# A change to a kernel

A Trainium2 kernel in raw Bass. Each change is traced through the code before it is run; then its result is given, and at the end why.

## The kernel

This version passes the check below. Parts that the changes do not touch are left out, as marked.

~~~python
from contextlib import ExitStack
import numpy as np
import concourse.bass as bass
from concourse import mybir
F32 = mybir.dt.float32
F32R = mybir.dt.float32r
U8 = mybir.dt.uint8
ALU = mybir.AluOpType
ACT = mybir.ActivationFunctionType
AX = mybir.AxisListType.X
D = 128
NB = 2
S = 256
SC = 512
T = NB * S
C = NB * SC
TT = T // 128
HD = 8
NH = 16
E0, I0 = 64, 64
G0, TG0, K0 = 8, 4, 6
NP = E0 // 2
KQ = 64
HP = NH // 2
E1, H1, K1 = 8, 512, 2
HC = H1 // 128
NEG = -1.0e30
IDENT = [("ident", D)]
FRONT = [("xT", T), ("WkvT", 2 * D), ("WqT", D)]
LOCAL = [("conv", 4), ("blocks", D), ("heads", NH), ("x_tok", T), ("WpT", D)]
CROSS = [("ctxT", C), ("KsT_w", D), ("QsT_w", D), ("Vs_w", D), ("QcT_w", D), ("KcT_w", D), ("Vc_w", D),
         ("gate_w", 2 * D), ("cols", 5)]
ROUTE = [("gw", E0), ("reset8", TT * G0), ("reset64", TT * E0), ("rw", E1)]
HEADS = [("wo", NH * KQ), ("causal", 128), ("half", 2)]
MASKED = [("Kr_w", 4 * D), ("Qr_w", 4 * D), ("V_w", D), ("O_w", D), ("qb", 4), ("kb", 4), ("sel", 5)]
PACKS = {"ident": IDENT, "front": FRONT, "local": LOCAL, "cross": CROSS, "route": ROUTE, "heads": HEADS, "masked": MASKED}
ROWS = [("bp", D), ("bvs", D), ("bvc", D), ("gbias", E0), ("bv", D), ("bo", D)]
SEL_LO_Q, SEL_LO_K, SEL_MASK, SEL_MAX, SEL_MAXES = range(5)
REPS = 3
HROWS = 32
ROW_MAX, ROW_MASK = REPS * HD, REPS * HD + 1
VW = HD + 1
def width(pack):
    return sum(n for _, n in pack)
def build(nc, packs, rows, bproj, maskin, pairs_w, heads_w, up_w, down_w, out):
    with ExitStack() as ctx:
# ... lines 47 to 53 left out
        def sb(name, shape, dt=F32, stack=ctx):
            return stack.enter_context(nc.sbuf_tensor(name, shape, dt))
        def sem(name):
            return ctx.enter_context(nc.semaphore(name))
        psum = ctx.enter_context(nc.psum_tensor("psum", [128, 8, 512], F32))
        pk = {n: sb("pk_" + n, [128, width(p)]) for n, p in PACKS.items() if n not in ("front", "local", "cross")}
        rowb = sb("rowb", [128, width(ROWS)])
        bpj = sb("bpj", [E1, D])
        maskb = sb("maskb", [128, C], U8)
        x_tok = sb("x_tok", [128, TT, D])
        res = sb("res", [128, TT, D])
        stats = sb("stats", [128, TT, 6])
        mv = sb("mv", [128, TT, 2])
        vare = sb("vare", [128, TT])
        rstd = sb("rstd", [128, TT])
        mhalf = sb("minus_half", [128, TT])
        one1 = sb("one", [128, 1])
        unused = sb("table_load_output", [128, 1])
        xT = sb("xT_f32", [128, T])
        xh = sb("xh", [128, T], F32R)
        xl = sb("xl", [128, T], F32R)
        identr = sb("identr", [128, 128], F32R)
        causr = sb("causr", [128, 128], F32R)
        KX = sb("k4_packed", [128, 4, C], F32R)
        Vf = sb("v4_packed", [128, C // 128 * NH * VW + HROWS - VW])
# ... lines 79 to 105 left out
        def place(n):
            o = 0
            for name, w in PACKS[n]:
                at[name] = pk[n][:, o:o + w]
                o += w
# ... lines 111 to 116 left out
        ident = at["ident"]
# ... lines 118 to 120 left out
        s_var = sem("variance")
        s_rstd = sem("rstd_powed")
        s_xn = sem("x_tile_normed")
        s_xT = sem("x_transposed")
        s_xh = sem("x_hi")
        s_xl = sem("x_lo")
        s_out = sem("output_stored")
        s_dve = sem("dve_step")
        s_pool = sem("pool_step")
        s_mh = sem("minus_half_set")
        block = ctx.enter_context(nc.Block())
        count = {"dve": 0, "pool": 0}
        def dstep(dve, ins):
            count["dve"] += 1
            ins.then_inc(s_dve, 1)
            dve.wait_ge(s_dve, count["dve"])
        def pstep(pool, ins):
            count["pool"] += 1
            ins.then_inc(s_pool, 1)
            pool.wait_ge(s_pool, count["pool"])
        def tiles(ap, n=TT):
            return ap.rearrange("p (t d) -> p t d", t=n)
        Y = tiles(psum[:, 7, :])
        def norm_vector(dve, n, zz=Y):
            dve.wait_ge(s_y, n + 1)
            for i in range(TT):
                ins = dve.bn_stats(stats[:, i, :], zz[:, i, :])
            dstep(dve, ins)
            for i in range(TT):
                ins = dve.bn_aggr(mv[:, i, :], stats[:, i, :])
            dstep(dve, ins)
            dve.tensor_scalar(vare[:], mv[:, :, 1], 1e-5, None, ALU.add).then_inc(s_var, 1)
            dve.wait_ge(s_rstd, n + 1)
            for i in range(TT):
                dve.tensor_scalar(x_tok[:, i, :], zz[:, i, :], mv[:, i, 0:1], rstd[:, i:i + 1],
                                  ALU.subtract, ALU.mult).then_inc(s_xn, 1)
        def norm_pool(pool, n):
            pool.wait_ge(s_var, n + 1)
            if n == 0:
                pool.wait_ge(s_mh, 1)
            pool.tensor_tensor(rstd[:], vare[:], mhalf[:], ALU.pow).then_inc(s_rstd, 1)
        def norm_tensor(pe, n):
            for i in range(TT):
                pe.wait_ge(s_xn, n * TT + i + 1)
                ins = pe.transpose(psum[:, 6, i * 128:i * 128 + 128], x_tok[:, i, :], ident)
            ins.then_inc(s_xT, 1)
        def norm_scalar(act, n):
            act.wait_ge(s_xT, n + 1)
            act.activation(xT[:] if n == 0 else xh[:], psum[:, 6, :], ACT.Copy).then_inc(s_xh, 1)
        def load_table(act, func):
            act.activation(unused[:], one1[:], func)
        def norm_lo(dve, n):
            dve.wait_ge(s_xh, n + 1)
            dve.tensor_tensor(xl[:], psum[:, 6, :], xh[:].bitcast(F32), ALU.subtract).then_inc(s_xl, 1)
        def residual_first(pe, r):
            pe.matmul(psum[:, 7, :], ident, r.rearrange("p t d -> p (t d)"), start=True, stop=False,
                      skip_group_check=True)
        def three(pe, out_, wh, wl, ah, al, start=True, stop=True, skip=False):
            pe.matmul(out_, wh, ah, start=start, stop=False, skip_group_check=skip)
            pe.matmul(out_, wl, ah, start=False, stop=False, skip_group_check=skip)
            return pe.matmul(out_, wh, al, start=False, stop=stop, skip_group_check=skip)
        def three_early(pe, n, out_, wh, wl):
            pe.wait_ge(s_xh, n + 1)
            pe.matmul(out_, wh, xh[:], start=True, stop=False)
            pe.matmul(out_, wl, xh[:], start=False, stop=False)
            pe.wait_ge(s_xl, n)
            return pe.matmul(out_, wh, xl[:], start=False, stop=True)
        kmin = sb("kmin", [128, TT, D], stack=early)
        kphi = sb("kphi", [128, TT, D], stack=early)
        qmin = sb("qmin", [128, T], stack=early)
        qphi = sb("qphi", [128, T], stack=early)
        v_one = sb("v_one", [128, TT, D + 1], stack=early)
# ... lines 193 to 219 left out
        def context_kq(pe, k):
            w, h = (at["KsT_w"], at["QsT_w"])[k // 2], k % 2
            if k == 0:
                pe.wait_ge(s_in["cross"], 16)
            if k >= 2:
                pe.wait_ge(s_cev, k - 1)
            pe.matmul(psum[:, 4 + k % 2, :], w, at["ctxT"][:, h * 512:h * 512 + 512],
                      start=True, stop=True).then_inc(s_cps, 1)
        def stage0_tensor(pe):
            pe.wait_ge(s_in["front"], 16)
            for a in range(2):
# ... lines 231 to 233 left out
                ins.then_inc(s_kv, 1)
            pe.matmul(psum[:, 0, :], at["WqT"], at["xT"], start=True, stop=True).then_inc(s_q, 1)
            pe.wait_ge(s_phi, 1)
            pe.wait_ge(s_v, 1)
# ... lines 238 to 276 left out
        def mask_rows(dve):
            sel = at["sel"]
            dve.wait_ge(s_in["mask"], 16)
            dve.wait_ge(s_in["masked"], 16)
            dstep(dve, dve.tensor_scalar(km[:], maskb[:], -NEG, NEG, ALU.mult, ALU.add))
            dve.tensor_scalar(kones[:], km[:], sel[:, SEL_MASK:SEL_MASK + 1], sel[:, SEL_MAXES:SEL_MAXES + 1],
                              ALU.mult, ALU.add).then_inc(s_mk, 1)
        def stage0_vector(dve):
            dve.wait_ge(s_kv, 1)
            dve.tensor_scalar(kmin[:], tiles(psum[:, 1, :]), 0.0, None, ALU.min).then_inc(s_km, 1)
            dve.wait_ge(s_ke, 1)
            dve.scalar_tensor_tensor(kphi[:], tiles(psum[:, 1, :]), 0.0, kmin[:], ALU.max, ALU.add).then_inc(s_phi, 1)
            dve.wait_ge(s_q, 1)
            dve.tensor_scalar(qmin[:], psum[:, 0, :], 0.0, None, ALU.min).then_inc(s_km, 1)
            dve.wait_ge(s_ke, 2)
            dve.scalar_tensor_tensor(qphi[:], psum[:, 0, :], 0.0, qmin[:], ALU.max, ALU.add).then_inc(s_phi, 1)
# ... lines 293 to 322 left out
        def stage0_scalar(act):
            act.wait_ge(s_km, 1)
            act.activation(kmin[:], kmin[:], ACT.Exp).then_inc(s_ke, 1)
            act.wait_ge(s_kv, 2)
            act.activation(v_one[:, :, 0:D], tiles(psum[:, 2, :]), ACT.Copy).then_inc(s_v, 1)
            act.wait_ge(s_km, 2)
            act.activation(qmin[:], qmin[:], ACT.Exp).then_inc(s_ke, 1)
            for k in range(4):
                act.wait_ge(s_cps, k + 1)
                act.activation((KsT, QsT)[k // 2][:, k % 2 * 512:k % 2 * 512 + 512], psum[:, 4 + k % 2, :],
                               ACT.Identity, bias=at["cols"][:, k // 2:k // 2 + 1]).then_inc(s_cev, 1)
            act.wait_ge(s_in["masked"], 16)
            for n in range(2):
                k4_scalar(act, n, (6, 3)[n])
            norm_scalar(act, 0)
        def stage0_pool(pool):
            pool.memset(mhalf[:], -0.5).then_inc(s_mh, 1)
            pool.memset(v_one[:, :, D:D + 1], 1.0).then_inc(s_vone, 1)
            pstep(pool, pool.memset(one1[:], 1.0))
            pool.wait_ge(s_in["ident"], 16)
            pool.tensor_tensor(identr[:], ident, one1[:].broadcast_to([128, 128]), ALU.mult).then_inc(s_ir, 1)
            pool.wait_ge(s_in["local"], 16)
            pool.wait_ge(s_in["rows"], 16)
            pool.tensor_tensor(res[:], tiles(at["x_tok"]),
                               at["bp"].rearrange("p (o d) -> p o d", o=1).broadcast_to([128, TT, D]),
                               ALU.add).then_inc(s_res, 1)
            pool.memset(Vx[:, :, :, HD:HD + 1], 1.0)
            pool.memset(Vf[:, C // 128 * NH * VW:], 0.0)
            pool.wait_ge(s_in["masked"], 16)
            norm_pool(pool, 0)
            for n in range(2):
                k4_pool(pool, n, 0)
                k4_pool(pool, n, 1)
# ... lines 356 to 369 left out
        def k4_tensor(pe, n, bank):
            if n >= 6:
                pe.wait_ge(s_k4a, n - 1)
            c = slice(n % 2 * 512, n % 2 * 512 + 512)
            pe.matmul(psum[:, bank, :], at["Kr_w"][:, n // 2 * D:n // 2 * D + D], at["ctxT"][:, c],
                      start=True, stop=False)
            pe.matmul(psum[:, bank, :], identr[:], kones[:, c], start=False, stop=True).then_inc(s_k4, 1)
        def k4_scalar(act, n, bank):
            act.wait_ge(s_k4, n + 1)
            if n >= 4:
                act.wait_ge(s_k4d, n - 3)
            bias = at["kb"][:, n // 2:n // 2 + 1]
            act.activation(kxf[:, n % 4, :], psum[:, bank, :], ACT.Identity, bias=bias)
            act.activation(kxr[:, n % 4, :], psum[:, bank, :], ACT.Identity, bias=bias).then_inc(s_k4a, 1)
        def k4_pool(pool, n, part):
            if part == 0:
                pool.wait_ge(s_k4a, n + 1)
                pstep(pool, pool.tensor_tensor(
                    kxr[:, n % 4, :].bitcast(F32), kxr[:, n % 4, :].bitcast(F32),
                    at["sel"][:, SEL_LO_K:SEL_LO_K + 1].broadcast_to([128, 512]), ALU.mult))
            else:
                pool.tensor_tensor(KX[:, n // 2, n % 2 * 512:n % 2 * 512 + 512], kxr[:, n % 4, :].bitcast(F32),
                                   kxf[:, n % 4, :], ALU.add).then_inc(s_k4d, 1)
        def v4_tensor(pe):
            for i in range(C // 128):
                ins = pe.matmul(psum[:, (4, 6)[i // 4], i % 4 * 128:i % 4 * 128 + 128],
                                at["ctxT"][:, i * 128:i * 128 + 128], at["V_w"], start=True, stop=True)
                if i % 4 == 3:
                    ins.then_inc(s_v4, 1)
        def v4_scalar(act):
            for a in range(2):
                act.wait_ge(s_v4, a + 1)
                act.activation(vf[:, 4 * a:4 * a + 4, :, :],
                               psum[:, (4, 6)[a], :].rearrange("p (t h d) -> p t h d", t=4, h=NH),
                               ACT.Copy).then_inc(s_v4a, 1)
        def v4_pool(pool):
            pool.wait_ge(s_v4a, 2)
            pool.tensor_tensor(Vx[:, :, :, 0:HD], vf,
                               at["bv"].rearrange("p (o h d) -> p o h d", o=1, h=NH).broadcast_to([128, 8, NH, HD]),
                               ALU.add).then_inc(s_vp, 1)
# ... lines 410 to 443 left out
        s_o2c = sem("context_attended_copied")
        s_g = sem("gate_summed")
        s_gt = sem("gate_tanh")
        s_mix = sem("gated")
        s_hbg = sem("half_gate_bias")
        BK2 = [0, 1, 7, 2]
        def s2_at(k):
            return psum[:, BK2[k // 2], k % 2 * S:k % 2 * S + S]
        def stage1_tensor(pe):
            pe.wait_ge(s_xh, 1)
            pe.matmul(psum[:, 0, :], at["QcT_w"], xT[:], start=True, stop=True).then_inc(s_p1, 1)
            pe.matmul(psum[:, 1, :], at["KcT_w"], xT[:], start=True, stop=True).then_inc(s_p1, 1)
            pe.wait_ge(s_p1c, 1)
            pe.wait_ge(s_cev, 4)
            pe.wait_ge(s_cvd, 1)
            for i in range(TT):
                pe.matmul(psum[:, 3 + i, :], QcT[:, i * 128:i * 128 + 128], KsT[:, i // 2 * SC:i // 2 * SC + SC],
                          start=True, stop=True).then_inc(s_s1, 1)
            for i in range(TT):
# ... lines 463 to 515 left out
        def stage1_scalar(act):
            for k, dst in enumerate((QcT, KcT)):
                act.wait_ge(s_p1, k + 1)
                act.activation(dst[:], psum[:, k, :], ACT.Identity,
                               bias=at["cols"][:, 2 + k:3 + k]).then_inc(s_p1c, 1)
            for i in range(TT):
                act.wait_ge(s_m1, i + 1)
# ... lines 523 to 528 left out
            for b in range(NB):
                act.wait_ge(s_t1, b + 1)
                act.activation(P1T[:, b, :, :].rearrange("p (a j) s -> p a (j s)", a=2),
                               psum[:, 3 + 2 * b:5 + 2 * b, :], ACT.Copy).then_inc(s_t1c, 1)
            stage2_early_scalar(act)
            act.wait_ge(s_o1, 1)
            act.activation(c2s[:], psum[:, 3, :], ACT.Copy).then_inc(s_o1c, 1)
            act.wait_ge(s_o2, 1)
            act.activation(s2c[:], psum[:, 4, :], ACT.Copy).then_inc(s_o2c, 1)
            act.wait_ge(s_g, 1)
            act.wait_ge(s_hbg, 1)
            act.activation(gth[:], psum[:, 6, :], ACT.Tanh, bias=hbg[:, 0:1], scale=0.5).then_inc(s_gt, 1)
            for n in range(2, 4):
                k4_scalar(act, n, n - 2)
            norm_scalar(act, 1)
        def stage1_vector(dve):
            dve.tensor_scalar(hbg[:], at["cols"][:, 4:5], 0.5, None, ALU.mult).then_inc(s_hbg, 1)
            for i in range(TT):
                dve.wait_ge(s_s1, i + 1)
                dstep(dve, dve.tensor_reduce(mx1[:, i:i + 1], psum[:, 3 + i, :], AX, ALU.max))
                dve.tensor_scalar(mx1[:, i:i + 1], mx1[:, i:i + 1], -SCALE1, None, ALU.mult).then_inc(s_m1, 1)
            dve.wait_ge(s_p1, 3)
            dve.tensor_tensor(Vc[:], tiles(psum[:, 2, :]),
# ... lines 552 to 581 left out
        def stage1_pool(pool):
            constants_pool(pool)
            norm_pool(pool, 1)
# ... lines 585 to 614 left out
        LOOPS = (NP - 4) // 4
        def bc(ap, n):
            return ap.rearrange("p (a o) -> p a o", o=1).broadcast_to([128, ap.shape[1], n])
# ... lines 618 to 633 left out
        def normalised(dve, v, chosen, n, eps, done):
            c_ = comb[:].rearrange("p t e -> p (t e)")[:, 0:TT * n].rearrange("p (t e) -> p t e", t=TT)
            dstep(dve, dve.tensor_tensor(c_, v, chosen, ALU.mult))
            dstep(dve, dve.tensor_reduce(wsum[:], c_, AX, ALU.add))
            if eps:
                dstep(dve, dve.tensor_scalar(wsum[:], wsum[:], eps, None, ALU.add))
            dstep(dve, dve.reciprocal(wsum[:], wsum[:]))
            dve.tensor_tensor(c_, c_, bc(wsum[:], n), ALU.mult).then_inc(done, 1)
        def load_pair(sp, p, slot):
            sp.dma_start(raw[:, slot, :], pairs_w[p + 1, :, :]).then_inc(s_gu[slot], 16)
        def stage2_sync(sp):
            for p in range(-1, 3):
                load_pair(sp, p, p % 4)
            with sp.Fori(0, LOOPS) as it:
                for j in range(4):
                    sp.wait_ge(s_wlo, it * 4 + j + 1)
                    load_pair(sp, it * 4 + j + 3, (j + 3) % 4)
            sp.wait_ge(s_wlo, NP - 3)
            load_pair(sp, NP - 1, (NP - 1) % 4)
        def constants_pool(pool):
            pool.wait_ge(s_in["route"], 16)
            pstep(pool, pool.tensor_copy(gwh[:], at["gw"]))
            pool.tensor_tensor(gwl[:], at["gw"], gwh[:].bitcast(F32), ALU.subtract)
            pstep(pool, pool.tensor_copy(rwh[:], at["rw"]))
            pool.tensor_tensor(rwl[:], at["rw"], rwh[:].bitcast(F32), ALU.subtract)
            pool.wait_ge(s_in["heads"], 16)
            pool.tensor_copy(causr[:], at["causal"]).then_inc(s_const, 1)
        def pair_lo(pool, p, slot):
            pool.wait_ge(s_whi, p + 2)
            pool.tensor_tensor(wlo[:, slot, :], raw[:, slot, 0:384], whi[:, slot, 0:384].bitcast(F32),
                               ALU.subtract).then_inc(s_wlo, 1)
# ... lines 665 to 685 left out
        def pair_h_hi(act, p, par):
            act.wait_ge(s_h, p + 2)
            act.activation(hhi[:, par, :], hh[:, par, :], ACT.Copy).then_inc(s_hhi, 1)
        def pair_hi(act, slot, turn):
            act.wait_ge(s_gu[slot], turn * 16 + 16)
            act.activation(whi[:, slot, :], raw[:, slot, :], ACT.Copy).then_inc(s_whi, 1)
        def pair_silu(act, p, par):
            act.wait_ge(s_pg, p + 2)
            act.wait_ge(s_h1, p)
            act.activation(sg[:, par, :], psum[:, par, :], ACT.Silu).then_inc(s_silu, 1)
        def stage2_early_scalar(act):
            for p in range(-1, 2):
                pair_hi(act, p % 4, 0)
        def stage2_scalar(act):
            act.wait_ge(s_lg, 1)
            act.activation(score[:], psum[:, 5, 0:TT * E0].rearrange("p (t e) -> p t e", t=TT), ACT.Tanh,
                           scale=0.5).then_inc(s_th, 1)
            act.wait_ge(s_pg, 1)
            act.activation(sg[:, 1, :], psum[:, 1, :], ACT.Silu).then_inc(s_silu, 1)
# ... lines 705 to 709 left out
            act.wait_ge(s_cT, 1)
            act.activation(combT[:], psum[:, 6, :], ACT.Copy).then_inc(s_combT, 1)
            pair_h_hi(act, -1, 1)
            with act.Fori(0, LOOPS) as it:
# ... lines 714 to 725 left out
            act.wait_ge(s_d, NP + 1)
            act.activation(moeT[:], psum[:, 6, :], ACT.Copy).then_inc(s_mT, 1)
            norm_scalar(act, 2)
        def pair_h1(dve, p, par):
            dve.wait_ge(s_silu, p + 2)
            dve.wait_ge(s_pu, p + 2)
            dve.tensor_tensor(h1[:, par, :], psum[:, 2 + par, :], sg[:, par, :], ALU.mult).then_inc(s_h1, 1)
        def pair_h(dve, p, par):
            dve.wait_ge(s_pc, p + 1)
            dve.wait_ge(s_h1, p + 2)
            if not isinstance(p, int) or p > 0:
                dve.wait_ge(s_hhi, p)
            dve.tensor_tensor(hh[:, par, :], psum[:, 4 + par, :], h1[:, par, :], ALU.mult).then_inc(s_h, 1)
        def pair_h_lo(dve, p, par):
            dve.wait_ge(s_hhi, p + 2)
            dve.tensor_tensor(hlo[:, par, :], hh[:, par, :], hhi[:, par, :].bitcast(F32), ALU.subtract).then_inc(s_hlo, 1)
        def stage2_vector(dve):
            dve.wait_ge(s_th, 1)
# ... lines 744 to 755 left out
            dstep(dve, dve.tensor_copy(combhl[:, :, 0:E0].bitcast(F32R), comb[:]))
            dve.tensor_tensor(combhl[:, :, E0:2 * E0], comb[:], combhl[:, :, 0:E0], ALU.subtract).then_inc(s_comb, 1)
            pair_h1(dve, -1, 1)
            dve.wait_ge(s_h1, 1)
# ... lines 760 to 775 left out
        def pair_gate_up(pe, p, slot, par):
            pe.wait_ge(s_wlo, p + 2)
            if not isinstance(p, int) or p > 0:
                pe.wait_ge(s_h1, p)
            three(pe, psum[:, par, :], whi[:, slot, 0:128], wlo[:, slot, 0:128], xh[:], xl[:]).then_inc(s_pg, 1)
            three(pe, psum[:, 2 + par, :], whi[:, slot, 128:256], wlo[:, slot, 128:256], xh[:], xl[:]).then_inc(s_pu, 1)
        def pair_spread(pe, p, slot, par):
            if not isinstance(p, int) or p > 1:
                pe.wait_ge(s_h, p)
            pe.matmul(psum[:, 4 + par, :], whi[:, slot, 384:512], combT[:], start=True, stop=True).then_inc(s_pc, 1)
        def pair_down(pe, p, slot, par, first=False, last=False):
            pe.wait_ge(s_hlo, p + 2)
            three(pe, psum[:, 6, :], whi[:, slot, 256:384], wlo[:, slot, 256:384], hhi[:, par, :], hlo[:, par, :],
                  start=first, stop=last, skip=True).then_inc(s_d, 1)
        def stage2_tensor(pe):
            pe.wait_ge(s_xh, 2)
            pe.wait_ge(s_const, 1)
            for i in range(TT):
                t, o_ = slice(i * 128, i * 128 + 128), psum[:, 5, i * E0:i * E0 + E0]
                pe.matmul(o_, xh[:, t], gwh[:], start=True, stop=False)
                pe.matmul(o_, xh[:, t], gwl[:], start=False, stop=False)
                pe.wait_ge(s_xl, 1)
                ins = pe.matmul(o_, xl[:, t], gwh[:], start=False, stop=True)
            ins.then_inc(s_lg, 1)
            pair_gate_up(pe, -1, 3, 1)
            pair_gate_up(pe, 0, 0, 0)
            v4_tensor(pe)
            pe.wait_ge(s_v4a, 1)
            k4_tensor(pe, 4, 4)
            pe.wait_ge(s_v4a, 2)
            k4_tensor(pe, 5, 6)
            k4_tensor(pe, 6, 4)
            k4_tensor(pe, 7, 6)
            residual_first(pe, x_tok[:])
            pe.wait_ge(s_k4a, 8)
            pe.wait_ge(s_comb, 1)
            for i in range(TT):
                ins = pe.transpose(psum[:, 6, i * 128:i * 128 + 128], combhl[:, i, :], ident)
            ins.then_inc(s_cT, 1)
            pair_gate_up(pe, 1, 1, 1)
            pe.wait_ge(s_combT, 1)
            pair_spread(pe, 0, 0, 0)
            pair_down(pe, -1, 3, 1, first=True)
            pair_spread(pe, 1, 1, 1)
            with pe.Fori(0, LOOPS) as it:
                for j in range(4):
                    pair_gate_up(pe, it * 4 + j + 2, (j + 2) % 4, j % 2)
                    pair_down(pe, it * 4 + j, j, j % 2)
                    pair_spread(pe, it * 4 + j + 2, (j + 2) % 4, j % 2)
            for p in range(NP - 4, NP):
                if p + 2 < NP:
                    pair_gate_up(pe, p + 2, (p + 2) % 4, p % 2)
                pair_down(pe, p, p % 4, p % 2, last=p == NP - 1)
                if p + 2 < NP:
                    pair_spread(pe, p + 2, (p + 2) % 4, p % 2)
            pe.wait_ge(s_mT, 1)
            for i in range(TT):
                ins = pe.matmul(Y[:, i, :], moeT[:, i * 128:i * 128 + 128], ident, start=False, stop=True,
                                skip_group_check=True)
            ins.then_inc(s_y, 1)
            norm_tensor(pe, 2)
        UN = 2 * HP
# ... lines 838 to 840 left out
        QS = sb("q_heads_scaled", [128, HP, T], stack=late)
        KS = sb("k_heads", [128, HP, T], stack=late)
        VS = sb("v_heads", [128, TT, HP, 128], stack=late)
        PP = sb("probs", [128, 3, 2, 384], stack=late)
        PT = sb("probs_T", [128, 2, 2, 384], stack=late)
# ... lines 846 to 865 left out
        heads_o = at["wo"].rearrange("p (n w) -> p n w", n=HP)
        FIRST = [j for p in range(4) for j in (("q", p), ("k", p))] + [("v", i) for i in range(TT)]
        FIRST += [j for p in range(4, HP) for j in (("q", p), ("k", p))]
        PROJ = FIRST + [("v", TT + i) for i in range(TT)]
        PBANK = [j % 6 for j in range(len(FIRST))] + [4, 5, 6, 4]
        by_act = [kind == "q" or (kind == "v" and n in (0, 2)) for kind, n in PROJ]
        def copied(j):
            return (s_ja, sum(by_act[:j + 1])) if by_act[j] else (s_jd, j + 1 - sum(by_act[:j + 1]))
        def stage3_sync(sp):
            sp.wait_ge(s_xn, 2 * TT)
            sp.wait_ge(s_k4d, 8)
            for p in range(HP):
                sp.dma_start(wsr[:, p, :], heads_w[p, :, :]).then_inc(s_wsr[p], 16)
        def head_split(pool, p):
            pool.wait_ge(s_wsr[p], 16)
            pstep(pool, pool.tensor_copy(wsh[:, p, :], wsr[:, p, :]))
            pool.tensor_tensor(wsl[:, p, :], wsr[:, p, :], wsh[:, p, :].bitcast(F32), ALU.subtract).then_inc(s_ws, 1)
        def head_norm(pool, u):
            w = u % 3
            pool.wait_ge(s_rs, u + 1)
            pool.tensor_tensor(PP[:, w, :, 0:256], PP[:, w, :, 0:256], bc(rsum[:, u % 2, 0:2], 256), ALU.mult)
            pool.tensor_tensor(PP[:, w, :, 256:384], PP[:, w, :, 256:384], bc(rsum[:, u % 2, 2:4], 128),
                               ALU.mult).then_inc(s_nr, 1)
        def stage3_early_pool(pool):
            for p in range(5):
                head_split(pool, p)
        def stage3_pool(pool):
            for p in range(5, HP):
                head_split(pool, p)
            for u in range(UN):
                head_norm(pool, u)
                if u == 4:
                    q4_weights_hi(pool)
                if u == 6:
                    q4_weights_lo(pool)
                if u == 8:
                    pool.memset(mxt[:], 0.0).then_inc(s_mz, 1)
            norm_pool(pool, 3)
        def head_project(pe, j):
# ... lines 905 to 910 left out
            if kind == "v":
                t, h = slice(n % TT * 128, n % TT * 128 + 128), n // TT * 4
                pe.wait_ge(s_ws, h + 4)
                if PBANK[j] == 6:
                    pe.wait_ge(s_xl, 2)
                wh, wl = wsh[:, h:h + 4, 256:384], wsl[:, h:h + 4, 256:384]
                pe.matmul(o_, xh[:, t], wh, start=True, stop=False)
                pe.matmul(o_, xh[:, t], wl, start=False, stop=False)
                pe.matmul(o_, xl[:, t], wh, start=False, stop=True).then_inc(s_jp, 1)
            else:
                w = slice(0, 128) if kind == "q" else slice(128, 256)
# ... lines 922 to 924 left out
                else:
                    three(pe, o_, wsh[:, n, w], wsl[:, n, w], xh[:], xl[:]).then_inc(s_jp, 1)
        def head_scores(pe, u):
            p, b, k = u // 2, u % 2, u % 2 * 2
# ... lines 929 to 976 left out
        def head_output(pe, u):
            p, b = u // 2, u % 2
            pe.wait_ge(s_ot, u + 1)
            for i in range(2):
                ins = pe.matmul(Y[:, 2 * b + i, :], OTs[:, u % 2, i * 128:i * 128 + 128], heads_o[:, p, :],
                                start=False, stop=p == HP - 1, skip_group_check=True)
            ins.then_inc(s_op if u < UN - 1 else s_y, 1)
# ... lines 984 to 1016 left out
        def stage3_scalar(act):
            load_table(act, ACT.Exp)
            for j, (kind, n) in enumerate(PROJ):
                if by_act[j]:
                    act.wait_ge(s_jp, j + 1)
                    if kind == "q":
                        act.activation(QS[:, n, :], psum[:, PBANK[j], :], ACT.Copy, scale=SCALE3).then_inc(s_ja, 1)
                    else:
                        act.activation(VS[:, n % TT, n // TT * 4:n // TT * 4 + 4, :],
                                       psum[:, PBANK[j], :].rearrange("p (a d) -> p a d", a=4),
                                       ACT.Copy).then_inc(s_ja, 1)
            for u in range(UN):
                head_exps(act, u)
            norm_scalar(act, 3)
        def head_copy(dve, j):
            kind, n = PROJ[j]
            dve.wait_ge(s_jp, j + 1)
            if kind == "k":
                dve.tensor_copy(KS[:, n, :], psum[:, PBANK[j], :]).then_inc(s_jd, 1)
            else:
                dve.tensor_copy(VS[:, n % TT, n // TT * 4:n // TT * 4 + 4, :],
                                psum[:, PBANK[j], :].rearrange("p (a d) -> p a d", a=4)).then_inc(s_jd, 1)
        def head_max(dve, u):
            k = u % 2 * 2
            dve.wait_ge(s_S, u + 1)
            if u >= 2:
                dve.wait_ge(s_ex, u - 1)
            dve.tensor_reduce(nmx[:, u % 2, 0:2], psum[:, k:k + 2, 0:256], AX, ALU.max, negate=True)
            dve.tensor_reduce(nmx[:, u % 2, 2:4], psum[:, k:k + 2, 256:384], AX, ALU.max, negate=True).then_inc(s_mx, 1)
        def head_inverse(dve, u):
            dve.wait_ge(s_ex, u + 1)
            if u >= 2:
                dve.wait_ge(s_nr, u - 1)
            dve.reciprocal(rsum[:, u % 2, :], sums[:, u % 2, :]).then_inc(s_rs, 1)
        def head_turn_copy(dve, u):
            dve.wait_ge(s_pt, u + 1)
            if u >= 2:
                dve.wait_ge(s_pv, u - 1)
            dve.tensor_copy(PT[:, u % 2, :, :], psum[:, 4:6, 0:384]).then_inc(s_ptc, 1)
        def head_out_copy(dve, u):
            dve.wait_ge(s_pv, u + 1)
            if u >= 2:
                dve.wait_ge(s_op, u - 1)
            dve.tensor_copy(OTs[:, u % 2, :], psum[:, 6, 0:256]).then_inc(s_ot, 1)
# ... lines 1061 to 1081 left out
        STEPS = 2 * 4
        QBANK = (7, 4, 5, 6)
        KBANK = (4, 5, 7)
# ... lines 1085 to 1098 left out
        s_xo = sem("attended4_normed")
        s_x4t = sem("attended4_turned")
        s_x4c = sem("attended4_turned_copied")
        O4 = tiles(psum[:, 2, :]).rearrange("p t (h w) -> p t h w", h=4)
        def q4_weights_hi(pool):
            pstep(pool, pool.tensor_copy(Qrh[:], at["Qr_w"]))
        def q4_weights_lo(pool):
            pool.tensor_tensor(Qrl[:], at["Qr_w"], Qrh[:].bitcast(F32), ALU.subtract).then_inc(s_qw, 1)
        def stage4_pool(pool):
            pool.wait_ge(s_xn, 4 * TT)
            pool.tensor_tensor(res[:], x_tok[:],
                               at["bo"].rearrange("p (o d) -> p o d", o=1).broadcast_to([128, TT, D]),
                               ALU.add).then_inc(s_res, 1)
            norm_pool(pool, 4)
        def q4_project(pe, t):
            w = slice(t * D, t * D + D)
            three(pe, psum[:, QBANK[t], :], Qrh[:, w], Qrl[:, w], xh[:], xl[:]).then_inc(s_qp, 1)
        def q4_scores(pe, m):
            t, b, i, pair = m // 8, m // 4 % 2, m // 2 % 2, 1 - m % 2
# ... lines 1118 to 1149 left out
        def q4_turn(pe, s):
            pe.wait_ge(s_xm, min(4 * s + 5, 4 * STEPS) if s else 4)
            for i in range(2):
                ins = pe.transpose(psum[:, 0 if s else 7, i * 128:i * 128 + 128], mxt[:, s % 2, i, :], ident)
            ins.then_inc(s_xt, 1)
# ... lines 1155 to 1184 left out
        def v4_turn(pe, t):
            pe.wait_ge(s_xc, t + 1)
            pe.wait_ge(s_xm, min(8 * t + 18, 4 * STEPS))
            if t:
                pe.wait_ge(s_xo, t)
            for i in range(TT):
                ins = pe.transpose(psum[:, 2, i * 128:i * 128 + 128], OS[:, i * 128:i * 128 + 128], ident)
            ins.then_inc(s_xr, 1)
# ... lines 1193 to 1234 left out
        def stage4_scalar(act):
            act.wait_ge(s_in["masked"], 16)
            def q_copy(t):
                act.wait_ge(s_qp, t + 1)
                b = at["qb"][:, t:t + 1]
                act.activation(xq[t], psum[:, QBANK[t], :], ACT.Identity, bias=b)
                act.activation(rq[:, t, :], psum[:, QBANK[t], :], ACT.Identity, bias=b).then_inc(s_qe, 1)
            def o_copy(t):
                act.wait_ge(s_xp, 4 * t + 4)
                act.activation(OS[:], psum[:, 6, :], ACT.Copy).then_inc(s_xc, 1)
            for t in range(4):
                q_copy(t)
            for n in range(8 * STEPS):
                act.wait_ge(s_ST, n + 1)
                if n >= PS4:
                    act.wait_ge(s_xp, (n - PS4) // 4 + 1)
                act.activation(P4[:, n % PS4, :], psum[:, KBANK[n % 3], :], ACT.Exp, scale=SCALE4).then_inc(s_xe, 1)
                if n % 16 == 3 and n > 16:
                    o_copy(n // 16 - 1)
            o_copy(3)
            act.wait_ge(s_x4t, 1)
            act.activation(aT4[:], psum[:, 0, :], ACT.Copy).then_inc(s_x4c, 1)
            norm_scalar(act, 4)
        def stage4_vector(dve):
            dve.wait_ge(s_mz, 1)
            def q_split(t):
                dve.wait_ge(s_qe, t + 1)
                dve.scalar_tensor_tensor(Yq[:, t, :], rq[:, t, :].bitcast(F32), at["sel"][:, SEL_LO_Q:SEL_LO_Q + 1],
                                         xq[t], ALU.mult, ALU.add).then_inc(s_qy, 1)
            def maxima(m):
                s, i, pair = m // 4, m // 2 % 2, 1 - m % 2
                dve.wait_ge(s_xs, m + 1)
                if s >= 2 and m % 4 == 0:
                    dve.wait_ge(s_xt, s - 1)
                rows = mxt[:, s % 2, i, :].rearrange("p (h r) -> p h r", h=4)
                dve.tensor_reduce(rows[:, 2 * pair:2 * pair + 2, ROW_MAX], psum[:, 2 * (m % 2):2 * (m % 2) + 2, :], AX,
                                  ALU.max).then_inc(s_xm, 1)
            def put_max(s):
                dve.wait_ge(s_xt, s + 1)
                if s == 0:
                    dve.wait_ge(s_qy, 1)
                t, q = s // 2, slice(s % 2 * S, s % 2 * S + S)
                dve.scalar_tensor_tensor(Qx[:, t, q], psum[:, 0 if s else 7, 0:S], at["sel"][:, SEL_MAX:SEL_MAX + 1],
                                         Yq[:, t, q].bitcast(F32), ALU.mult, ALU.add).then_inc(s_xq, 1)
            def norm_heads(t):
                dve.wait_ge(s_xr, t + 1)
                dstep(dve, dve.reciprocal(rs4[:], O4[:, :, :, HD]))
                dve.tensor_tensor(att4[:, :, t * 32:t * 32 + 32].rearrange("p t (h d) -> p t h d", h=4),
                                  O4[:, :, :, 0:HD],
                                  rs4[:].rearrange("p t (h o) -> p t h o", o=1).broadcast_to([128, TT, 4, HD]),
                                  ALU.mult).then_inc(s_xo, 1)
# ... lines 1286 to 1311 left out
        OS = sb("attended4_T_raw", [128, T], stack=late6)
# ... lines 1313 to 1321 left out
        acc = sb("experts_summed", [128, TT, D], stack=late5)
# ... lines 1323 to 1336 left out
        s_fc = sem("expert_hidden_chunk_summed")
        s_ge = sem("expert_hidden_chunk_gelu")
        s_pj = sem("expert_output")
        s_ac = sem("expert_added")
        def load_up(sp, e, slot):
            sp.dma_start(upr[:, slot, :], up_w[e, :, :]).then_inc(s_up[slot], 16)
        def load_down(sp, e, slot):
            sp.dma_start(dnr[:, slot, :], down_w[e, :, :]).then_inc(s_dn[slot], 16)
        def stage5_sync(sp):
            sp.wait_ge(s_xn, 4 * TT)
            for e in range(2):
                load_up(sp, e, e)
                load_down(sp, e, e)
            with sp.Fori(0, E1 // 2 - 1) as it:
                for j in range(2):
                    sp.wait_ge(s_fb, it * 2 + j + 1)
                    load_up(sp, it * 2 + j + 2, j)
                    sp.wait_ge(s_pj, it * 2 + j + 1)
                    load_down(sp, it * 2 + j + 2, j)
        def expert_split(pool, e, par, turn):
            pool.wait_ge(s_up[par], turn * 16 + 16)
            pool.tensor_tensor(fch[:, par, :], upr[:, par, 0:H1], one1[:].broadcast_to([128, H1]),
                               ALU.mult).then_inc(s_fh, 1)
            pool.wait_ge(s_fh, e + 1)
            pool.tensor_tensor(fcl[:, par, :], upr[:, par, 0:H1], fch[:, par, :].bitcast(F32),
                               ALU.subtract).then_inc(s_fl, 1)
            pool.tensor_tensor(fcb[:, par, :], upr[:, par, H1:H1 + HC], one1[:].broadcast_to([128, HC]),
                               ALU.mult).then_inc(s_fb, 1)
        def stage5_pool(pool):
            expert_split(pool, 0, 0, 0)
            expert_split(pool, 1, 1, 0)
            with pool.Fori(0, E1 // 2 - 1) as it:
                for j in range(2):
                    pool.wait_ge(s_ge, it * 8 + j * 4 + 4)
                    expert_split(pool, it * 2 + j + 2, j, it + 1)
            norm_pool(pool, 5)
        def expert_up(pe, e, par, first=False):
            pe.wait_ge(s_fl, e + 1)
            for c in range(HC):
                if not first:
                    pe.wait_ge(s_ge, (e - 1) * 4 + c + 1)
                w = slice(c * 128, c * 128 + 128)
                three(pe, psum[:, c, :], fch[:, par, w], fcl[:, par, w], xh[:], xl[:]).then_inc(s_fc, 1)
        def expert_down(pe, e, par, turn):
            pe.wait_ge(s_dn[par], turn * 16 + 16)
            pe.wait_ge(s_ge, e * 4 + 4)
            pe.wait_ge(s_ac, e if isinstance(e, int) else e + 1)
            for i in range(TT):
                for c in range(HC):
                    ins = pe.matmul(psum[:, 4 + par, i * 128:i * 128 + 128], hT[:, par, c, i * 128:i * 128 + 128],
                                    dnr[:, par, c * D:c * D + D], start=c == 0, stop=c == HC - 1)
            ins.then_inc(s_pj, 1)
        def stage5_tensor(pe):
            pe.wait_ge(s_xh, 5)
            pe.wait_ge(s_xl, 4)
            for i in range(TT):
                t = slice(i * 128, i * 128 + 128)
                ins = three(pe, psum[:, 5, i * E1:i * E1 + E1], xh[:, t], xl[:, t], rwh[:], rwl[:])
            ins.then_inc(s_l5, 1)
            expert_up(pe, 0, 0, first=True)
            with pe.Fori(0, E1 // 2 - 1) as it:
                for j in range(2):
                    expert_up(pe, it * 2 + j + 1, 1 - j)
                    expert_down(pe, it * 2 + j, j, it)
            pe.wait_ge(s_c5, 1)
            for i in range(TT):
                ins = pe.transpose(psum[0:E1, 6, i * 128:i * 128 + 128], comb5[:, i, :], ident)
            ins.then_inc(s_c5t, 1)
            expert_up(pe, E1 - 1, 1)
            expert_down(pe, E1 - 2, 0, E1 // 2 - 1)
            pe.wait_ge(s_c5c, 1)
            pe.wait_ge(s_in["bproj"], 16)
            for i in range(TT):
                ins = pe.matmul(Y[:, i, :], cT5[:, i * 128:i * 128 + 128], bpj[:], start=True, stop=True)
            ins.then_inc(s_y, 1)
            expert_down(pe, E1 - 1, 1, E1 // 2 - 1)
        def expert_gelu(act, e, par):
            act.wait_ge(s_fb, e + 1)
            for c in range(HC):
                act.wait_ge(s_fc, e * 4 + c + 1)
                act.activation(hT[:, par, c, :], psum[:, c, :], ACT.Gelu_apprx_tanh,
                               bias=fcb[:, par, c:c + 1]).then_inc(s_ge, 1)
        def stage5_scalar(act):
            act.wait_ge(s_d5, 1)
            act.activation(p5[:], p5[:], ACT.Exp).then_inc(s_e5, 1)
            load_table(act, ACT.Gelu_apprx_tanh)
            expert_gelu(act, 0, 0)
            with act.Fori(0, E1 // 2 - 1) as it:
                for j in range(2):
                    expert_gelu(act, it * 2 + j + 1, 1 - j)
            act.wait_ge(s_c5t, 1)
            act.activation(cT5[:], psum[0:E1, 6, :], ACT.Copy).then_inc(s_c5c, 1)
            expert_gelu(act, E1 - 1, 1)
        def expert_add(dve, e, par):
            dve.wait_ge(s_ac, e + 1)
            dve.wait_ge(s_pj, e + 1)
            for i in range(TT):
                ins = dve.scalar_tensor_tensor(acc[:, i, :], psum[:, 4 + par, i * 128:i * 128 + 128],
                                               comb5e[:, i, e, :], acc[:, i, :], ALU.mult, ALU.add)
            ins.then_inc(s_ac, 1)
        comb5 = comb[:].rearrange("p t e -> p (t e)")[:, 0:TT * E1].rearrange("p (t e) -> p t e", t=TT)
        comb5e = comb[:].rearrange("p t e -> p (t e)")[:, 0:TT * E1].rearrange("p (t e o) -> p t e o", t=TT, o=1)
        def stage5_vector(dve):
            lg = psum[:, 5, 0:TT * E1].rearrange("p (t e) -> p t e", t=TT)
            dve.wait_ge(s_l5, 1)
            dstep(dve, dve.tensor_reduce(mx5[:], lg, AX, ALU.max))
            dve.tensor_tensor(p5[:], lg, bc(mx5[:], E1), ALU.subtract).then_inc(s_d5, 1)
            dve.tensor_copy(acc[:], x_tok[:]).then_inc(s_ac, 1)
            dve.wait_ge(s_e5, 1)
            dstep(dve, dve.tensor_reduce(mx5[:], p5[:], AX, ALU.add))
# ... lines 1447 to 1465 left out
        def _(sp):
            for n in ("front", "ident", "local"):
                sp.dma_start(pk[n][:], packs[n]).then_inc(s_in[n], 16)
            sp.dma_start(rowb[:], rows.broadcast_to([128, width(ROWS)])).then_inc(s_in["rows"], 16)
            sp.dma_start(maskb[:], maskin.broadcast_to([128, C])).then_inc(s_in["mask"], 16)
            sp.dma_start(bpj[:], bproj).then_inc(s_in["bproj"], 16)
            for n in ("cross", "masked", "route", "heads"):
                sp.dma_start(pk[n][:], packs[n]).then_inc(s_in[n], 16)
            stage2_sync(sp)
            stage3_sync(sp)
            stage5_sync(sp)
            for i in range(0, TT, 2):
                sp.wait_ge(s_xn, (6 - 1) * TT + i + 2)
                sp.dma_start(out[:, i:i + 2, :], x_tok[:, i:i + 2, :]).then_inc(s_out, 16)
            sp.wait_ge(s_out, 32)
        @block.tensor
        def _(pe):
            stage0_tensor(pe)
            stage1_tensor(pe)
            stage2_tensor(pe)
            stage3_tensor(pe)
            stage4_tensor(pe)
            stage5_tensor(pe)
        @block.vector
        def _(dve):
            stage0_vector(dve)
            stage1_vector(dve)
            stage2_vector(dve)
            stage3_vector(dve)
            stage4_vector(dve)
            stage5_vector(dve)
        @block.scalar
        def _(act):
            stage0_scalar(act)
            stage1_scalar(act)
            stage2_scalar(act)
            stage3_scalar(act)
            stage4_scalar(act)
            stage5_scalar(act)
        @block.gpsimd
        def _(pool):
            stage0_pool(pool)
            stage1_pool(pool)
            stage2_pool(pool)
            stage3_pool(pool)
            stage4_pool(pool)
            stage5_pool(pool)
def kernel(**inputs):
# ... lines 1514 to 1517 left out
    def col(v):
        return v.reshape(-1, 1)
    def tok(v):
        return v.reshape(-1, 128, v.shape[-1]).transpose(1, 0, 2).reshape(128, -1)
# ... lines 1522 to 1533 left out
    def packed_heads(w):
        w4 = np.zeros((4, 4, HROWS // HD, HD, w.shape[-1]), f)
        w4[:, :, :REPS] = w.reshape(4, 4, 1, HD, -1)
        return w4.reshape(4, 128, -1)
    def packed_w(w):
        return packed_heads(w).transpose(2, 0, 1).reshape(128, -1)
    def packed_b(b):
        return packed_heads(b.reshape(D, 1))[:, :, 0].T
    pair = (np.arange(NP)[:, None, None] * 2 + part[None, None, :] // I0)
# ... lines 1543 to 1581 left out
    aps = {n: nc.dram_tensor(n, a.shape, mybir.dt.from_np(a.dtype), kind="ExternalInput").ap()
           for n, a in arrays.items()}
    out = nc.dram_tensor("out", (T, D), F32, kind="ExternalOutput").ap()
# ... lines 1585 to 1590 left out
~~~

## The check

Each version is built for the chip and then run in the instruction-level simulator with its race detector on. The run must end, and the outputs must be finite and agree with the reference within bounds. A version can fail by a data race, a semaphore race, a deadlock, NaN or inf, wrong values, a read of memory that it has not written, or a refusal by the build. The simulator fills memory that was never written with NaN and refuses most reads of bytes that still belong to an earlier tile. The race detector takes semaphore waits and drains, with what follows from them, as order. Queue order serves between TensorE's matmuls and transposes, except in the row-tile case below; on another engine it does not order a compute instruction's write after an earlier compute instruction's read, whatever the distance. It also counts as data races, when nothing orders them, two engines on one PSUM bank and 32-partition quadrant, reads included; two matmuls from different row tiles of one tiling mode into one bank and quadrant; and two Pool instructions in which different Q7 cores both read or both write the same 16 partitions, the cores being counted from each operand's start partition. A wait on an engine's compute instruction covers its earlier compute instructions. Most reads of SBUF or PSUM bytes last written under another tensor's name are refused, padding included.

## Change 1, to the kernel above

~~~diff
--- before.py
+++ after.py
@@ -64,9 +64,8 @@
         res = sb("res", [128, TT, D])
         stats = sb("stats", [128, TT, 6])
         mv = sb("mv", [128, TT, 2])
-        vare = sb("vare", [128, TT])
+        nmr = sb("minus_mean_rstd", [128, TT])
         rstd = sb("rstd", [128, TT])
-        mhalf = sb("minus_half", [128, TT])
         one1 = sb("one", [128, 1])
         unused = sb("table_load_output", [128, 1])
         xT = sb("xT_f32", [128, T])
@@ -127,7 +126,8 @@
         s_out = sem("output_stored")
         s_dve = sem("dve_step")
         s_pool = sem("pool_step")
-        s_mh = sem("minus_half_set")
+        s_nm = sem("minus_mean_rstd_made")
+        s_xa = sem("x_tile_normed_act")
         block = ctx.enter_context(nc.Block())
         count = {"dve": 0, "pool": 0}
         def dstep(dve, ins):
@@ -148,30 +148,41 @@
             dstep(dve, ins)
             for i in range(TT):
                 ins = dve.bn_aggr(mv[:, i, :], stats[:, i, :])
-            dstep(dve, ins)
-            dve.tensor_scalar(vare[:], mv[:, :, 1], 1e-5, None, ALU.add).then_inc(s_var, 1)
+            ins.then_inc(s_var, 1)
             dve.wait_ge(s_rstd, n + 1)
-            for i in range(TT):
+            dve.wait_ge(s_var, n + 1)
+            dve.scalar_tensor_tensor(nmr[:], mv[:, :, 0], -1.0, rstd[:], ALU.mult, ALU.mult).then_inc(s_nm, 1)
+            for i in (0, 2):
                 dve.tensor_scalar(x_tok[:, i, :], zz[:, i, :], mv[:, i, 0:1], rstd[:, i:i + 1],
                                   ALU.subtract, ALU.mult).then_inc(s_xn, 1)
         def norm_pool(pool, n):
             pool.wait_ge(s_var, n + 1)
-            if n == 0:
-                pool.wait_ge(s_mh, 1)
-            pool.tensor_tensor(rstd[:], vare[:], mhalf[:], ALU.pow).then_inc(s_rstd, 1)
+            pool.tensor_scalar(rstd[:], mv[:, :, 1], 1e-5, -0.5, ALU.add, ALU.pow).then_inc(s_rstd, 1)
         def norm_tensor(pe, n):
             for i in range(TT):
-                pe.wait_ge(s_xn, n * TT + i + 1)
+                pe.wait_ge(s_xa if i % 2 else s_xn, n * 2 + i // 2 + 1)
                 ins = pe.transpose(psum[:, 6, i * 128:i * 128 + 128], x_tok[:, i, :], ident)
-            ins.then_inc(s_xT, 1)
+                if i % 2:
+                    ins.then_inc(s_xT, 1)
+        def norm_tiles(act, n, zz=Y):
+            act.wait_ge(s_nm, n + 1)
+            for i in (1, 3):
+                act.activation(x_tok[:, i, :], zz[:, i, :], ACT.Identity, bias=nmr[:, i:i + 1],
+                               scale=rstd[:, i:i + 1]).then_inc(s_xa, 1)
         def norm_scalar(act, n):
-            act.wait_ge(s_xT, n + 1)
-            act.activation(xT[:] if n == 0 else xh[:], psum[:, 6, :], ACT.Copy).then_inc(s_xh, 1)
+            norm_tiles(act, n)
+            for h in range(2):
+                act.wait_ge(s_xT, 2 * n + h + 1)
+                c = slice(h * 256, h * 256 + 256)
+                act.activation(xT[:, c] if n == 0 else xh[:, c], psum[:, 6, c], ACT.Copy).then_inc(s_xh, 1)
         def load_table(act, func):
             act.activation(unused[:], one1[:], func)
         def norm_lo(dve, n):
-            dve.wait_ge(s_xh, n + 1)
-            dve.tensor_tensor(xl[:], psum[:, 6, :], xh[:].bitcast(F32), ALU.subtract).then_inc(s_xl, 1)
+            for h in range(2):
+                dve.wait_ge(s_xh, 2 * n + h + 1)
+                c = slice(h * 256, h * 256 + 256)
+                ins = dve.tensor_tensor(xl[:, c], psum[:, 6, c], xh[:, c].bitcast(F32), ALU.subtract)
+            ins.then_inc(s_xl, 1)
         def residual_first(pe, r):
             pe.matmul(psum[:, 7, :], ident, r.rearrange("p t d -> p (t d)"), start=True, stop=False,
                       skip_group_check=True)
@@ -180,7 +191,7 @@
             pe.matmul(out_, wl, ah, start=False, stop=False, skip_group_check=skip)
             return pe.matmul(out_, wh, al, start=False, stop=stop, skip_group_check=skip)
         def three_early(pe, n, out_, wh, wl):
-            pe.wait_ge(s_xh, n + 1)
+            pe.wait_ge(s_xh, 2 * n + 2)
             pe.matmul(out_, wh, xh[:], start=True, stop=False)
             pe.matmul(out_, wl, xh[:], start=False, stop=False)
             pe.wait_ge(s_xl, n)
@@ -336,7 +347,6 @@
                 k4_scalar(act, n, (6, 3)[n])
             norm_scalar(act, 0)
         def stage0_pool(pool):
-            pool.memset(mhalf[:], -0.5).then_inc(s_mh, 1)
             pool.memset(v_one[:, :, D:D + 1], 1.0).then_inc(s_vone, 1)
             pstep(pool, pool.memset(one1[:], 1.0))
             pool.wait_ge(s_in["ident"], 16)
@@ -450,7 +460,7 @@
         def s2_at(k):
             return psum[:, BK2[k // 2], k % 2 * S:k % 2 * S + S]
         def stage1_tensor(pe):
-            pe.wait_ge(s_xh, 1)
+            pe.wait_ge(s_xh, 2)
             pe.matmul(psum[:, 0, :], at["QcT_w"], xT[:], start=True, stop=True).then_inc(s_p1, 1)
             pe.matmul(psum[:, 1, :], at["KcT_w"], xT[:], start=True, stop=True).then_inc(s_p1, 1)
             pe.wait_ge(s_p1c, 1)
@@ -788,7 +798,7 @@
             three(pe, psum[:, 6, :], whi[:, slot, 256:384], wlo[:, slot, 256:384], hhi[:, par, :], hlo[:, par, :],
                   start=first, stop=last, skip=True).then_inc(s_d, 1)
         def stage2_tensor(pe):
-            pe.wait_ge(s_xh, 2)
+            pe.wait_ge(s_xh, 4)
             pe.wait_ge(s_const, 1)
             for i in range(TT):
                 t, o_ = slice(i * 128, i * 128 + 128), psum[:, 5, i * E0:i * E0 + E0]
@@ -872,7 +882,8 @@
         def copied(j):
             return (s_ja, sum(by_act[:j + 1])) if by_act[j] else (s_jd, j + 1 - sum(by_act[:j + 1]))
         def stage3_sync(sp):
-            sp.wait_ge(s_xn, 2 * TT)
+            sp.wait_ge(s_xn, 2 * 2)
+            sp.wait_ge(s_xa, 2 * 2)
             sp.wait_ge(s_k4d, 8)
             for p in range(HP):
                 sp.dma_start(wsr[:, p, :], heads_w[p, :, :]).then_inc(s_wsr[p], 16)
@@ -1105,7 +1116,8 @@
         def q4_weights_lo(pool):
             pool.tensor_tensor(Qrl[:], at["Qr_w"], Qrh[:].bitcast(F32), ALU.subtract).then_inc(s_qw, 1)
         def stage4_pool(pool):
-            pool.wait_ge(s_xn, 4 * TT)
+            pool.wait_ge(s_xn, 4 * 2)
+            pool.wait_ge(s_xa, 4 * 2)
             pool.tensor_tensor(res[:], x_tok[:],
                                at["bo"].rearrange("p (o d) -> p o d", o=1).broadcast_to([128, TT, D]),
                                ALU.add).then_inc(s_res, 1)
@@ -1343,7 +1355,8 @@
         def load_down(sp, e, slot):
             sp.dma_start(dnr[:, slot, :], down_w[e, :, :]).then_inc(s_dn[slot], 16)
         def stage5_sync(sp):
-            sp.wait_ge(s_xn, 4 * TT)
+            sp.wait_ge(s_xn, 4 * 2)
+            sp.wait_ge(s_xa, 4 * 2)
             for e in range(2):
                 load_up(sp, e, e)
                 load_down(sp, e, e)
@@ -1387,7 +1400,7 @@
                                     dnr[:, par, c * D:c * D + D], start=c == 0, stop=c == HC - 1)
             ins.then_inc(s_pj, 1)
         def stage5_tensor(pe):
-            pe.wait_ge(s_xh, 5)
+            pe.wait_ge(s_xh, 10)
             pe.wait_ge(s_xl, 4)
             for i in range(TT):
                 t = slice(i * 128, i * 128 + 128)
@@ -1427,6 +1440,7 @@
             act.wait_ge(s_c5t, 1)
             act.activation(cT5[:], psum[0:E1, 6, :], ACT.Copy).then_inc(s_c5c, 1)
             expert_gelu(act, E1 - 1, 1)
+            norm_tiles(act, 5, acc[:])
         def expert_add(dve, e, par):
             dve.wait_ge(s_ac, e + 1)
             dve.wait_ge(s_pj, e + 1)
@@ -1475,7 +1489,8 @@
             stage3_sync(sp)
             stage5_sync(sp)
             for i in range(0, TT, 2):
-                sp.wait_ge(s_xn, (6 - 1) * TT + i + 2)
+                sp.wait_ge(s_xn, (6 - 1) * 2 + i // 2 + 1)
+                sp.wait_ge(s_xa, (6 - 1) * 2 + i // 2 + 1)
                 sp.dma_start(out[:, i:i + 2, :], x_tok[:, i:i + 2, :]).then_inc(s_out, 16)
             sp.wait_ge(s_out, 32)
         @block.tensor
~~~

### Trace

1. The diff, hunk by hunk.
 - Buffers: `vare` and `mhalf` go; `nmr` [128, 4] comes.
 - Semaphores: `s_mh` goes; `s_nm` and `s_xa` come.
 - `norm_vector`: `s_var` moves to the last `bn_aggr`; a `scalar_tensor_tensor` makes `nmr`; the normalising loop covers tiles 0 and 2 only.
 - `norm_pool`: one `tensor_scalar` with add then pow, reading `mv[:, :, 1]`.
 - `norm_tensor`: waits alternate between `s_xn` and `s_xa`; `s_xT` rises twice per norm.
 - `norm_tiles` (new, ScalarE): tiles 1 and 3 from `zz`, default `Y`, which is PSUM bank 7.
 - `norm_scalar`: calls `norm_tiles`, then copies bank 6 in two halves, with `s_xh` twice per norm.
 - `norm_lo`: two halves, one `s_xl`.
 - `three_early`, stages 1, 2 and 5 of TensorE: `s_xh` thresholds doubled.
 - The `mhalf` memset goes from `stage0_pool`.
 - `stage3_sync`, `stage4_pool`, `stage5_sync` and the output loop: `s_xn` and `s_xa` counted at 2 per norm.
 - `stage5_scalar` ends with `norm_tiles(act, 5, acc[:])`.

2. Counts. Per norm, `s_xn` gains 2, `s_xa` 2, and in norms 0 to 4 `s_xT` 2 and `s_xh` 2; `s_xl` as before.
 `norm_tensor` for n = 0 waits: i=0 on `s_xn` 1, i=1 on `s_xa` 1, i=2 on `s_xn` 2, i=3 on `s_xa` 2. For n = 4: 9, 9, 10, 10.
 `s_xh` after norm n stands at 2n+2: stage 1 waits 2, stage 2 waits 4, stage 5 waits 10, and `three_early` 2n+2. These agree.
 The output loop for i=0 waits 11 on both, for i=2 waits 12; norm 5 lifts each from 10 to 12. The counts close.

3. Is the statistics chain ordered? `ins.then_inc(s_var, 1)` sits on the last `bn_aggr`, and a wait on an engine's compute instruction covers its earlier compute instructions, so all four aggregates are done when Pool reads `mv[:, :, 1]`.
 VectorE waits both `s_rstd` n+1 and `s_var` n+1 before reading `mv` and `rstd`. The added wait replaces the removed `dstep`.
 ScalarE takes `nmr` and `rstd` after `s_nm`, which follows `s_rstd`. Every byte of `nmr` is written by the `scalar_tensor_tensor` before its first read. This closes.

4. Legality of the new operands. Pool's `tensor_scalar` reads and writes SBUF only, which suits the rule that Pool has no PSUM access. The ScalarE activation takes per-partition bias and scale in SBUF and computes func(scale·in + bias), so the value is z·rstd − mean·rstd, the same as the VectorE form. VectorE's `scalar_tensor_tensor` has two SBUF inputs, both starting at partition 0. No refusal is seen here.

5. Can the new waits hang? ScalarE's `norm_tiles` waits `s_nm`, made after `s_y`, `s_var` and `s_rstd`, none of which depends on a later ScalarE instruction of that norm. TensorE then waits `s_xn` and `s_xa`, which both engines raise without needing TensorE again.
 The second `norm_scalar` copy needs `s_xT` 2n+2, which needs only the tiles of step 2. No cycle appears in the printed lines.

6. Now the sharing of bank 7. The VectorE lines, in order, are:
 `dve.scalar_tensor_tensor(nmr[:], ...).then_inc(s_nm, 1)`
 `for i in (0, 2): dve.tensor_scalar(x_tok[:, i, :], zz[:, i, :], ...).then_inc(s_xn, 1)`
 ScalarE does `act.wait_ge(s_nm, n + 1)` and then `act.activation(x_tok[:, i, :], zz[:, i, :], ...)` for i in (1, 3).
 For n = 1, `norm_scalar(act, 1)` passes no `zz`, so ScalarE reads `psum[:, 7, 128:256]` and `psum[:, 7, 384:512]`. A default `norm_vector` has VectorE reading `psum[:, 7, 0:128]` and `psum[:, 7, 256:384]`.
 The question is whether anything separates the two streams. `s_nm` is raised before VectorE's reads, not after them. VectorE does not wait `s_xa`, and ScalarE does not wait `s_xn`.
 The columns are disjoint, but all 128 partitions of the same 2 KiB bank are touched by both. The Trainium skill's PSUM page states that ScalarE and VectorE on one bank and quadrant at once raise a collision, reads against reads and disjoint columns included. The check counts this as a data race. The suspicion does not close.
 The `norm_vector` calls of norms 0 to 4 lie in left-out lines, so this pair rests on their default `zz`; the next step does not need it.

7. Bank 6 between TensorE and ScalarE. `norm_tensor` does `if i % 2: ins.then_inc(s_xT, 1)`, so `s_xT` becomes 2n+1 after transposes 0 and 1.
 ScalarE then runs the h=0 copy of `psum[:, 6, 0:256]`. Meanwhile TensorE, after `s_xn` 2n+2, writes `psum[:, 6, 256:384]`, and after `s_xa` 2n+2 `psum[:, 6, 384:512]`.
 Could `s_xa` 2n+2 hold TensorE back until the copy is over? In `norm_scalar`, `norm_tiles` issues both activations, i=1 and i=3, before the copies. `s_xa` therefore reaches 2n+2 without the h=0 copy having finished, and TensorE waits for nothing that follows that copy.
 In norm 0, TensorE's write of tile 2 and ScalarE's read of columns 0 to 255 hit one bank with no order. This fault is in printed lines, apart from the call of `norm_tensor` for norm 0.

8. Bank 6 between VectorE and ScalarE. `norm_lo` at h=0 waits `s_xh` 2n+1 and reads `psum[:, 6, 0:256]`, while ScalarE goes on to read `psum[:, 6, 256:512]` for h=1 after `s_xT` 2n+2, with no wait on VectorE. TensorE's transposes 2 and 3 can also still be pending when VectorE reads. Before the change the single `s_xh` followed the whole ScalarE copy, so VectorE came after it. This is a third unordered pair on one bank, for norms 1 to 4 where `norm_lo` runs.

9. The last norm uses `acc[:]`, which is SBUF, so the bank rule does not apply: two engines read `acc` and write different tiles of `x_tok`. `s_nm` 6 comes after VectorE's statistics, which in turn depend on `acc` being complete. The output DMA waits both counters. This place is clean.

10. The arithmetic is equivalent, the counters agree and no cycle is visible. The earliest fault lies in norm 0: the bank 6 overlap of TensorE and ScalarE, and the bank 7 overlap of VectorE and ScalarE as far as the default `zz` holds. Both are unordered on every schedule, whether or not they collide in time. The forecast is a data race by PSUM bank conflict.

Verdict before the run: it fails with a data race (chance of passing: 3 in 100).

### Result

The version was refused by the build.

~~~text
AssertionError: tensor_scalar on nc.gpsimd: op0=add and op1=pow must each be one of bypass, add, subtract, mult, max, min, is_equal, is_gt, is_ge, is_le, is_lt, the Pool engine's TENSOR_SCALAR op set (neuron-cc: NCC_IXCG966 "Instruction engine check failed (Pool)"; a bit-vector op pair is a Vector-engine-only form there, NCC_IBIR766). not_equal and the bit-vector ops run on nc.vector.tensor_scalar; divide, pow, mod and abs_max on neither engine's tensor_scalar
  line 1520, in build: @block.gpsimd
  line 1522, in _: stage0_pool(pool)
  line 362, in stage0_pool: norm_pool(pool, 0)
  line 160, in norm_pool: pool.tensor_scalar(rstd[:], mv[:, :, 1], 1e-5, -0.5, ALU.add, ALU.pow).then_inc(s_rstd, 1)
~~~

## Why change 1 failed

Another version passed the same check. Against the failing version (the hunks that bear on the fault; one other is left out):

~~~diff
--- before.py
+++ after.py
@@ -64,8 +64,9 @@
         res = sb("res", [128, TT, D])
         stats = sb("stats", [128, TT, 6])
         mv = sb("mv", [128, TT, 2])
-        nmr = sb("minus_mean_rstd", [128, TT])
+        vare = sb("vare", [128, TT])
         rstd = sb("rstd", [128, TT])
+        mhalf = sb("minus_half", [128, TT])
         one1 = sb("one", [128, 1])
         unused = sb("table_load_output", [128, 1])
         xT = sb("xT_f32", [128, T])
@@ -126,7 +127,8 @@
         s_out = sem("output_stored")
         s_dve = sem("dve_step")
         s_pool = sem("pool_step")
-        s_nm = sem("minus_mean_rstd_made")
+        s_mh = sem("minus_half_set")
+        s_nm = sem("x_less_mean")
         s_xa = sem("x_tile_normed_act")
         block = ctx.enter_context(nc.Block())
         count = {"dve": 0, "pool": 0}
@@ -141,6 +143,7 @@
         def tiles(ap, n=TT):
             return ap.rearrange("p (t d) -> p t d", t=n)
         Y = tiles(psum[:, 7, :])
+        XB = (0, 2, 5, 0, 0)
         def norm_vector(dve, n, zz=Y):
             dve.wait_ge(s_y, n + 1)
             for i in range(TT):
@@ -148,40 +151,44 @@
             dstep(dve, ins)
             for i in range(TT):
                 ins = dve.bn_aggr(mv[:, i, :], stats[:, i, :])
-            ins.then_inc(s_var, 1)
+            dstep(dve, ins)
+            dve.tensor_scalar(vare[:], mv[:, :, 1], 1e-5, None, ALU.add).then_inc(s_var, 1)
+            for i in (1, 3):
+                ins = dve.tensor_scalar(x_tok[:, i, :], zz[:, i, :], mv[:, i, 0:1], None, ALU.subtract)
+            ins.then_inc(s_nm, 1)
             dve.wait_ge(s_rstd, n + 1)
-            dve.wait_ge(s_var, n + 1)
-            dve.scalar_tensor_tensor(nmr[:], mv[:, :, 0], -1.0, rstd[:], ALU.mult, ALU.mult).then_inc(s_nm, 1)
             for i in (0, 2):
                 dve.tensor_scalar(x_tok[:, i, :], zz[:, i, :], mv[:, i, 0:1], rstd[:, i:i + 1],
                                   ALU.subtract, ALU.mult).then_inc(s_xn, 1)
         def norm_pool(pool, n):
             pool.wait_ge(s_var, n + 1)
-            pool.tensor_scalar(rstd[:], mv[:, :, 1], 1e-5, -0.5, ALU.add, ALU.pow).then_inc(s_rstd, 1)
+            if n == 0:
+                pool.wait_ge(s_mh, 1)
+            pool.tensor_tensor(rstd[:], vare[:], mhalf[:], ALU.pow).then_inc(s_rstd, 1)
         def norm_tensor(pe, n):
             for i in range(TT):
                 pe.wait_ge(s_xa if i % 2 else s_xn, n * 2 + i // 2 + 1)
-                ins = pe.transpose(psum[:, 6, i * 128:i * 128 + 128], x_tok[:, i, :], ident)
+                ins = pe.transpose(psum[:, (6, XB[n])[i // 2], i * 128:i * 128 + 128], x_tok[:, i, :], ident)
                 if i % 2:
                     ins.then_inc(s_xT, 1)
-        def norm_tiles(act, n, zz=Y):
+        def norm_tiles(act, n):
             act.wait_ge(s_nm, n + 1)
+            act.wait_ge(s_rstd, n + 1)
             for i in (1, 3):
-                act.activation(x_tok[:, i, :], zz[:, i, :], ACT.Identity, bias=nmr[:, i:i + 1],
-                               scale=rstd[:, i:i + 1]).then_inc(s_xa, 1)
+                act.activation(x_tok[:, i, :], x_tok[:, i, :], ACT.Copy, scale=rstd[:, i:i + 1]).then_inc(s_xa, 1)
         def norm_scalar(act, n):
             norm_tiles(act, n)
             for h in range(2):
                 act.wait_ge(s_xT, 2 * n + h + 1)
                 c = slice(h * 256, h * 256 + 256)
-                act.activation(xT[:, c] if n == 0 else xh[:, c], psum[:, 6, c], ACT.Copy).then_inc(s_xh, 1)
+                act.activation(xT[:, c] if n == 0 else xh[:, c], psum[:, (6, XB[n])[h], c], ACT.Copy).then_inc(s_xh, 1)
         def load_table(act, func):
             act.activation(unused[:], one1[:], func)
         def norm_lo(dve, n):
             for h in range(2):
                 dve.wait_ge(s_xh, 2 * n + h + 1)
                 c = slice(h * 256, h * 256 + 256)
-                ins = dve.tensor_tensor(xl[:, c], psum[:, 6, c], xh[:, c].bitcast(F32), ALU.subtract)
+                ins = dve.tensor_tensor(xl[:, c], psum[:, (6, XB[n])[h], c], xh[:, c].bitcast(F32), ALU.subtract)
             ins.then_inc(s_xl, 1)
         def residual_first(pe, r):
             pe.matmul(psum[:, 7, :], ident, r.rearrange("p t d -> p (t d)"), start=True, stop=False,
@@ -347,6 +354,7 @@
                 k4_scalar(act, n, (6, 3)[n])
             norm_scalar(act, 0)
         def stage0_pool(pool):
+            pool.memset(mhalf[:], -0.5).then_inc(s_mh, 1)
             pool.memset(v_one[:, :, D:D + 1], 1.0).then_inc(s_vone, 1)
             pstep(pool, pool.memset(one1[:], 1.0))
             pool.wait_ge(s_in["ident"], 16)
~~~

The refusal comes from one line of `norm_pool`: `pool.tensor_scalar(rstd[:], mv[:, :, 1], 1e-5, -0.5, ALU.add, ALU.pow)`. The deciding rule is in the message: on `nc.gpsimd`, both ops of a `tensor_scalar` must be in the Pool engine's TENSOR_SCALAR op set. `add` is listed there and `pow` is not. The message adds that `pow` runs on neither engine's `tensor_scalar`, so the fused form has no legal engine. The builder raises at the first call, `norm_pool(pool, 0)` in `stage0_pool`, before there is a program to simulate.

The change had merged two legal instructions. The kernel before it added 1e-5 on VectorE, `dve.tensor_scalar(vare[:], mv[:, :, 1], 1e-5, None, ALU.add)`. Pool then raised the result to a power with a different instruction, `pool.tensor_tensor(rstd[:], vare[:], mhalf[:], ALU.pow)`, its exponent held in a tile of -0.5.

The repair brings this pair back, with `vare`, `mhalf`, the memset of `mhalf`, `s_mh` and the wait on it for n == 0. The illegal instruction is gone and the same value, (variance + 1e-5) to the power -0.5, is computed, so this is a cure and not a silenced check.

On a chip. The build refuses this version, so no program exists and nothing reaches a chip.

The trace in hindsight. Step 4 went wrong. It says "Pool's `tensor_scalar` reads and writes SBUF only, which suits the rule that Pool has no PSUM access" and ends "No refusal is seen here". It tested memory and left the two ops untested, assuming that any ALU op is legal on any instruction. The diff gave the cue: the removed code kept add and pow apart, with a memset tile as exponent, though a scalar -0.5 would have been simpler. The op set itself is stated only by the message.

Steps 6 to 8 name bank conflicts that the printed lines support, but the build stopped first, so they were not run; step 10 ranked them without a build refusal ahead of them.

The passing version has none of the three. VectorE there writes `x_tok` tiles 1 and 3 less the mean, and ScalarE only scales them in SBUF. The second pair of transposes goes to bank `XB[n]`, which is 0, 2 or 5, never 6.

To carry over. When a change fuses two instructions into one `tensor_scalar` on Pool, check each op, and not only the operands' memory, against the set that this engine takes for that instruction. `pow` accepted in a Pool `tensor_tensor` does not make it legal in `tensor_scalar`.
